# A change to a kernel

A Trainium2 kernel in raw Bass. Each change is traced through the code before it is run; then its result is given, and at the end why.

## The inputs

From the reference program:

~~~python
kernel_name = 'mk_vit_tower_d2_tok_img1024_r4_e839d7'
~~~

The reference program's inputs, by name, type and shape:

~~~text
x: float32 [16, 3, 96, 96]
L0_tok_ln1_w: float32 [768]
L0_tok_ln1_b: float32 [768]
L0_tok_lin_w: float32 [768, 256]
L0_tok_lin_b: float32 [256]
L0_tok_ln2_w: float32 [256]
L0_tok_ln2_b: float32 [256]
L0_tok_pos_embedding: float32 [1, 37, 256]
L0_tok_cls_token: float32 [1, 1, 256]
L0_attn_Wq: float32 [256, 256]
L0_attn_bq: float32 [256]
L0_attn_Wkv: float32 [32, 256]
L0_attn_bkv: float32 [32]
L0_attn_Wo: float32 [256, 256]
L0_attn_bo: float32 [256]
L0_ffn_gate_w: float32 [256, 8]
L0_ffn_gate_bias: float32 [8]
L0_ffn_w_gate: float32 [8, 256, 128]
L0_ffn_w_up: float32 [8, 256, 128]
L0_ffn_w_down: float32 [8, 128, 256]
L0_ffn_sw_gate: float32 [256, 256]
L0_ffn_sw_up: float32 [256, 256]
L0_ffn_sw_down: float32 [256, 256]
L1_attn_Wq: float32 [256, 256]
L1_attn_bq: float32 [256]
L1_attn_Wk: float32 [256, 256]
L1_attn_Wv: float32 [256, 256]
L1_attn_bv: float32 [256]
L1_attn_Wo: float32 [256, 256]
L1_attn_bo: float32 [256]
L1_attn_lna_w: float32 [256]
L1_attn_lnc_w: float32 [16]
L1_attn_lnd_w: float32 [16]
L1_attn_Wlq: float32 [16, 16]
L1_attn_blq: float32 [16]
L1_attn_Wlk: float32 [16, 16]
L1_attn_blk: float32 [16]
L1_attn_Wlv: float32 [16, 16]
L1_attn_blv: float32 [16]
L1_attn_temp: float32 []
L1_attn_threshold: float32 []
L1_attn_factor: float32 []
L1_ffn_w_gate: float32 [768, 256]
L1_ffn_w_up: float32 [768, 256]
L1_ffn_w_down: float32 [256, 768]
~~~

## The kernel

This version passes the check below. Parts that the changes do not touch are left out, as marked.

~~~python
from contextlib import ExitStack
import concourse.bass as bass
from concourse import mybir
F32 = mybir.dt.float32
ALU = mybir.AluOpType
ACT = mybir.ActivationFunctionType
AX = mybir.AxisListType
P = 128
B = 16
NG = 6
T = NG * NG + 1
PS = 16
# ... lines 13 to 17 left out
NT = B * T
TT = 5
LAST = NT - (TT - 1) * P
NP = TT * P
CB = B // 2
CH = CB * T
KW = NH * T
G3 = 3 * T
QROWS = 4 * 2 * NH * T + 48
RT = 5
SLOTS = CB + 1
R = 2 * NH * T
NE = 8
EI = 128
NX = NE + 2
FI = 768
FC = FI // P
FN = FC * NT
# ... lines 36 to 42 stand in the diff
SM = HD ** -0.5
MAGIC = 1.5 * 2.0 ** 23
QA = 32767.0
QWT = 7.0
TINY = 1e-12
# ... lines 48 to 53 stand in the diff
N_CONSTS = 1
N_COLS = 3 + 4 + 3
N_SMALL_W = 3 + 3 + 1
N_ATTN_W = 6 + 1 + 1
PK = 2 * NC
PV = NC * PS * PS
DA = D + 1 + NG
POOL_CHUNKS = (4, 5)
TR = T + 2
def fills():
    def channel(c, gs=range(2)):
        f.extend((("xp", 2 * c + half, g), "act") for g in gs for half in range(2))
    f = [(("ln",), "act")]
    f.extend((("ad", t), "act") for t in range(TT))
# ... lines 68 to 75 left out
    f.extend((("y", t), "dve") for t in range(TT))
    f.extend((("wT", n), "act") for n in ("q0", "o0"))
# ... lines 78 to 82 left out
    f.extend((("xT", 0, i), "act") for i in (1, 2))
# ... lines 84 to 87 left out
    f.extend((("S", u, j), "dve") for u in range(2) for j in range(4))
    f.append((("v0",), "values"))
    for u in range(2):
        f.extend((("PT", u, t), "act" if u == 0 or t % 2 == 0 else "dve") for t in range(RT))
        f.extend((("PV", u, g), "act") for g in range(2))
    f.extend((("wo", 0, j), "dve") for j in range(3))
    f.extend((key, "act") for key in (("pw", 0), ("wc", "q"), ("pw", 1), ("wc", 1), ("wc", 2), ("wc", 3), ("cst",)))
    for i in range(3):
        f.append((("xT", 1, i), "act"))
    f.extend((("lg", c), "act") for c in range(2))
# ... lines 98 to 111 left out
    f.extend((("nc", "k", 1, u), "act") for u in us)
# ... lines 113 to 116 left out
    f.extend((("fw", n), "act") for n in (2, 3, 4, 5))
    f.append((("wT", "o1"), "act"))
    f.extend((("nc", "k", 2, u), "act") for u in us)
    f.extend((("vt", u), "act") for u in us)
    for a in (1, 2, 3):
# ... lines 122 to 124 left out
        if a == 1:
            f.extend((("vr", 0, j), "dve") for j in range(4))
            f.extend((("vr", 1, j), "act" if j < 2 else "dve") for j in range(4))
        else:
            f.extend((("out", a - 1, u), "act") for u in us)
        if a == 2:
            f.extend((("xT", 3, i), "late") for i in (1, 2))
        f.extend((("fPT", a, u), "act") for u in us)
        if a == 1:
            f.extend((("nv", 2, u), "act") for u in us)
# ... lines 135 to 138 left out
        f.extend((("O", a, u), "dve") for u in us)
        if a == 1:
            f.append((("nc", "k", 3, 1), "act"))
        f.extend((("OT", a, u), "dve") for u in us)
        if a < 3:
            f.extend((("nc", "q", a + 1, u), "dve") for u in us)
        if a == 1:
            f.extend((("nv", 3, u), "act") for u in us)
    f.extend((("out", 3, u), "dve") for u in us)
    f.append((("wo", 1, 0), "dve"))
    f.extend((("fw", n), "act") for n in range(6, 9))
    f.append((("xT", 3, 0), "act"))
    f.append((("mx", 0), "dve"))
# ... lines 152 to 158 stand in the diff
FILL = {key: n for n, (key, _) in enumerate(FILLS)}
assert len(FILL) == len(FILLS)
ROOTS = ["image", *(("embedded", t) for t in range(2))]
for _t in range(2, TT):
    ROOTS.extend((("placed", _t - 2), ("embedded", _t)))
ROOTS.extend(("placed", _t) for _t in range(TT - 2, TT))
ROOTS.extend(("ffn", "latent", "late", "first"))
ROOT = {key: n + 1 for n, key in enumerate(ROOTS)}
XN_LATENT, XN_LATE = 2 * TT, 2 * TT + 2
XN_FIRST = XN_LATE + TT - 2
NTH = {}
for _who in ("act", "dve", "rates", "values", "late"):
    for _n, _key in enumerate(k for k, w in FILLS if w == _who):
# ... lines 172 to 177 left out
def build(nc, i, out):
    with ExitStack() as ctx:
        def sb(name, *shape):
            return ctx.enter_context(nc.sbuf_tensor(name, list(shape), F32))
        def sem(name):
            return ctx.enter_context(nc.semaphore(name))
        QK = CB * KW
        VX = 6 * 3 * 2 * 2 * HD
        XI = NC * PS * NG * PS
        BIG = XI + PK * NT + 3 * KD * NE * EI
        big = sb("big", P, BIG)
        small = sb("small", P, 2 * VX + 3 * FC * D)
        probs = big[:, 0:2 * RT * SLOTS * T].rearrange("p (u t s k) -> p u t s k", u=2, t=RT, s=SLOTS)
        assert 2 * RT * SLOTS * T <= 2 * QK
        vals = small[:, 0:VX].rearrange("p (g s h d) -> p g s h d", g=6, s=3, h=2)
        at = [0]
        def cut(region, n):
            at[0] += n
            return region[:, at[0] - n:at[0]]
        img = cut(big, XI)
        patT = cut(big, PK * NT).rearrange("p (k t) -> p k t", k=PK)
        patT_bt = patT.rearrange("p k (t b) -> p k b t", b=B)
        w_eg = cut(big, KD * NE * EI).rearrange("p (k e i) -> p k e i", k=KD, e=NE)
        w_eu = cut(big, KD * NE * EI).rearrange("p (k e i) -> p k e i", k=KD, e=NE)
        w_sg = cut(big, KD * D).rearrange("p (k i) -> p k i", k=KD)
        w_su = cut(big, KD * D).rearrange("p (k i) -> p k i", k=KD)
        k_two, k_three = (cut(big, KD * D).rearrange("p (k n) -> p k n", k=KD) for _ in range(2))
        assert at[0] <= BIG and at[0] - 2 * KD * D >= KD * B * P * 3
        at[0] = 2 * QK
        w_ed = cut(big, NE * D).rearrange("p (e n) -> p e n", e=NE)
        w_sd = cut(big, KD * D).rearrange("p (k n) -> p k n", k=KD)
        assert at[0] <= XI + PK * NT
        at[0] = 0
        fkeys = [cut(big, KD * B * P).rearrange("p (u m h k) -> p u m h k", u=2, m=B, h=NH) for _ in range(3)]
        at[0] = 0
        gate = cut(big, FC * NT)
# ... lines 214 to 220 stand in the diff
        raw.update({n: cut(small, KD * D).rearrange("p (o i) -> p o i", o=KD) for n in ("v1", "o1", "q1", "k1")})
        at[0] = 2 * VX
        fraw = [cut(small, FC * D) for _ in range(3)]
        assert PK * D == FC * D and 2 * VX + FC * D >= at[0] - 2 * FC * D
# ... lines 225 to 230 stand in the diff
        att = sb("att", P, KD * NP)
        attT = att[:, :].rearrange("p (k t) -> p k t", k=KD)
        wT = {n: sb("wT_" + n, P, KD, D) for n in raw}
        composed = {"q": wT["q1"], 1: wT["k1"], 2: k_two, 3: k_three}
        wkvT = sb("wkvT", P, KD, 2, HD)
        fT = [sb("fT0", P, KD, FI), sb("fT1", P, KD, FI), sb("fT2", P, FC, D)]
        patches = [v[0:96, :, :].rearrange("p a b -> p (a b)").rearrange("p (n e) -> p n e", n=NG) for v in fT]
        qT = sb("qT", P, QROWS)
        qT_bth = qT[:, 0:4 * R].rearrange("p (b t h) -> p h b t", b=4, h=2 * NH)
        kT = sb("kT", P, 2, 2 * T)
# ... lines 241 to 251 left out
        at[0] = 0
        ln_rows = cut(cur, PV // 2)[0:4, :]
        mean_row, c_row = cut(cur, D), cut(cur, D)
        ln_cols = cut(cur, 4 * NC).rearrange("p (c v k) -> p c v k", c=NC, v=2)
        col_sums = cut(cur, D)
        ln_spread = cut(cur, PK * P).rearrange("p (k m) -> p k m", k=PK)
        of_group = cut(cur, TT * NG).rearrange("p (t w) -> p t w", t=TT)
        rtok = cut(cur, TT)
        hid = cur[:, 0:3 * NT].rearrange("p (n t) -> p n t", n=3)
# ... lines 261 to 270 left out
        silu = cen_all[:, 0:2 * HP].rearrange("p (c t) -> p c t", c=2)
# ... lines 272 to 277 left out
        token_of = rsd_all[0:TR, 0:NT].rearrange("p (t b) -> p b t", b=B)
# ... lines 279 to 337 left out
        bs = sb("bs", P, 3, FC * NB)
        bi = sb("bi", P, 3, FC * NB)
        mx = sb("mx", P, 8)
        gmx = sb("gmx", P, 8)
        part = sb("part", P, 2 * FC)
        qs = sb("qs", P, 6, 2)
# ... lines 344 to 386 left out
        image_rows_ready = sem("image_rows_ready")
        fw_ready = sem("fw_ready")
        mx_ready = sem("mx_ready")
        wl8_ready = sem("wl8_ready")
        gate_on_grid = sem("gate_on_grid")
        temps_ready = sem("temps_ready")
        temps_rooted = sem("temps_rooted")
        sig_done = sem("sig_done")
        up_scaled = sem("up_scaled")
        x_scaled = sem("x_scaled")
# ... lines 397 to 402 stand in the diff
        q_bias_ready = sem("q_bias_ready")
        constants_ready = sem("constants_ready")
        def filled(eng, key):
            eng.wait_ge(bank_filled, FILL[key] + 1)
        def emptied(eng, key):
            who, nth = NTH[key]
            eng.wait_ge(emptied_by[who], nth)
        def bank_of(key):
            return banks[FILL[key] % 8]
        def take(eng, key):
            filled(eng, key)
            return bank_of(key)
# ... lines 415 to 420 left out
        def _(sp):
# ... lines 422 to 432 left out
            for n, name in enumerate(("lq", "lk", "lv")):
# ... lines 434 to 451 left out
            for k in range(KD):
                rows = slice(k * P, (k + 1) * P)
# ... lines 454 to 461 left out
            for n, name in enumerate(("w_gate", "w_up")):
                sp.dma_start(fraw[n].rearrange("p (o i) -> p o i", o=FC),
# ... lines 464 to 473 left out
        def _(pool):
            links = [0]
            def link(ins):
                links[0] += 1
                ins.then_inc(pool_chain, 1)
                pool.wait_ge(pool_chain, links[0])
# ... lines 480 to 493 left out
            pool.memset(magic_c[:, 0:1], MAGIC)
            pool.memset(magic_c[:, 1:2], -MAGIC)
# ... lines 496 to 509 left out
            pool.tensor_copy(image_of[:, 0:NT].rearrange("p (t b) -> p b t", b=B)[:, :, 1:T].rearrange("p b (g w) -> p b g w", g=NG),
# ... lines 511 to 520 left out
            for k in POOL_CHUNKS:
                v = lin_w[:, k, :]
                link(pool.tensor_scalar(v, v, ln_cols[:, k // 2, 0, k % 2:k % 2 + 1], 1.0, ALU.mult, ALU.mult))
                pool.tensor_tensor(v, v, mean_row, ALU.subtract).then_inc(weights_centred_pool, 1)
# ... lines 525 to 527 left out
            for t in range(TT - 2):
                pool.wait_ge(rstd_ready, ROOT["placed", t])
                pool.tensor_scalar(xn[:, t, :], h[:, t, :], mv[:, t, 0:1], rstd[:, t:t + 1],
                                   ALU.subtract, ALU.mult).then_inc(xn_by_pool, 1)
# ... lines 532 to 556 left out
            bv, blv, blk, bq = slice(0, 2), slice(2, 3), slice(3, 4), slice(4, 6)
# ... lines 558 to 599 left out
        def _(act):
            links = [0]
            def link(ins):
                links[0] += 1
                ins.then_inc(act_chain, 1)
                act.wait_ge(act_chain, links[0])
            def empty(ins):
                ins.then_inc(emptied_by["act"], 1)
            for n, name in enumerate(("L0_tok_ln1_w", "L0_tok_ln1_b")):
# ... lines 609 to 615 left out
            def inverse_root(rows, cols, scale=1.0, bias=eps_c):
                roots[0] += 1
                act.wait_ge(var_ready, roots[0])
                link(act.activation(var[0:rows, cols], mv[0:rows, cols, 1], ACT.Ln, scale=scale, bias=bias[0:rows, 0:1]))
                act.activation(rstd[0:rows, cols], var[0:rows, cols], ACT.Exp, scale=-0.5).then_inc(rstd_ready, 1)
            act.preload_act_table_set("natural_log_exp_and_others")
            def channel(c, gs=range(2)):
                for g in gs:
                    for k in (2 * c, 2 * c + 1):
                        b = take(act, ("xp", k, g))
                        empty(act.copy(patch_columns(k, g), patches_turned(b)))
            b = take(act, ("ln",))
            empty(act.copy(ln_cols.rearrange("p c v k -> p (c v k)"), b[:, 0:4 * NC]))
            for t in range(TT):
                b = take(act, ("ad", t))
                empty(act.copy(addend[:, t, :], b[:, 0:DA]))
            channel(0)
            b = take(act, ("cs",))
            empty(act.copy(col_sums, b[:, 0:D]))
# ... lines 635 to 639 left out
            inverse_root(96, slice(0, NG))
            channel(2)
            def attn_weight(n):
                b = take(act, ("wT", n))
                empty(act.copy(wT[n].rearrange("p k o -> p (k o)"), b[:, :]))
            def powers(n):
                b = take(act, ("pw", n))
                empty(act.copy(wlT[:, 5 + 3 * n:8 + 3 * n, :].rearrange("p m n -> p (m n)"), b[:, 0:3 * P]))
# ... lines 648 to 650 left out
            def root_of(of, t):
                inverse_root(LAST if (of, t) == ("embedded", TT - 1) else P, slice(t, t + 1))
# ... lines 653 to 658 left out
            empty(act.copy(wkvT.rearrange("p k n d -> p (k n d)"), b[:, 0:4 * HD]))
            def turned(n, scales=None, js=range(3)):
                for j in js:
                    b = take(act, ("xT", n, j))
                    tiles = 2 if j < 2 else 1
                    for k in range(KD):
                        dst = xT[:, k, 2 * j * P:(2 * j + tiles) * P].rearrange("p (t c) -> p t c", c=P)
                        src = b[:, 0:tiles * D].rearrange("p (t k c) -> p t k c", k=KD, c=P)[:, :, k, :]
                        if scales is None:
                            ins = act.copy(dst, src)
# ... lines 669 to 672 left out
            def tokens_turned(j):
                b = take(act, ("xT", 0, j))
                tiles, ts = (2, 2 * P // B) if j < 2 else (1, LAST // B)
                for k in range(KD):
                    dst = xT[:, k, 0:NT].rearrange("p (b t) -> p t b", t=T)[:, 2 * j * P // B:2 * j * P // B + ts, :]
                    if j < 2:
                        ins = act.copy(dst.rearrange("p (m t) b -> p m t b", m=tiles),
                                       b[:, :].rearrange("p (m k t b) -> p k m t b", m=tiles, k=KD, b=B)[:, k])
                    else:
                        ins = act.copy(dst, b[:, k * P:k * P + LAST].rearrange("p (t b) -> p t b", b=B))
# ... lines 683 to 685 left out
            empty(act.copy(bqh[:, :], b[:, 0:2 * NH]))
# ... lines 687 to 690 left out
            for g in range(1, 6, 2):
# ... lines 692 to 695 left out
                for x in range(min(3, 2 * NH - 3 * g)):
                    n = 3 * g + x
                    ins = act.activation(qT_bth[:, n], b[:, x * 4 * T:(x + 1) * 4 * T].rearrange("p (b t) -> p b t", b=4),
                                         ACT.Identity, bias=bqh[:, n:n + 1])
# ... lines 700 to 704 left out
            def probs_turned(u, t):
                b = take(act, ("PT", u, t))
                n = min(P, R - t * P)
                empty(act.copy(probsT[u][:, :, t * P:t * P + n], b[0:G3, 0:3 * P].rearrange("p (g r) -> p g r", g=3)[:, :, 0:n]))
            def heads_out(u, g):
                b = take(act, ("PV", u, g))
                m = CB * u + 4 * g
                empty(act.copy(attT[:, :, 0:NT].rearrange("p i (t b) -> p b i t", b=B)[:, m:m + 4],
# ... lines 713 to 730 left out
            def weight_turned(n):
                w, j = n // 3, n % 3
                b = take(act, ("fw", n))
                if w < 2:
                    empty(act.copy(fT[w][:, :, j * D:(j + 1) * D], b[:, :].rearrange("p (k o) -> p k o", k=KD)))
                else:
                    empty(act.copy(fT[2][:, 2 * j:2 * j + 2, :], b[:, :].rearrange("p (c o) -> p c o", c=2)))
# ... lines 738 to 742 left out
            inverse_root(P, slice(0, TT))
            composed_weights(3)
            b = take(act, ("cst",))
            empty(act.copy(cst_parts.rearrange("p s v -> p (s v)"), b[:, 0:6 * len(CONSTANT_OF)]))
            turned(1)
            for c in range(2):
                b = take(act, ("lg", c))
                empty(act.copy(logits[:, c * NP // 2:(c + 1) * NP // 2], b[0:NE, 0:NP // 2]))
            b = take(act, ("lgT",))
            empty(act.activation(sc.rearrange("p t e -> p (t e)"), b[:, 0:TT * NE], ACT.Sigmoid))
            for e in range(NX + 1):
                if e < NX:
                    for c in range(2):
# ... lines 756 to 758 left out
                        empty(act.activation(silu[:, c, :], b[:, 0:HP], ACT.Silu))
            act.preload_act_table_set("natural_log_exp_and_others")
            inverse_root(P, slice(0, 2), 1.0 + EPS, eps2_c)
# ... lines 762 to 769 left out
            def keys_squared_(a, u):
                b = take(act, ("nc", "k", a, u))
                bias = c_keys[:, a - 1:a]
                if a > 1:
                    act.activation(cen[:, KEYS[a, u] - 2, :], b[:, 0:CF], ACT.Identity, bias=bias)
# ... lines 775 to 777 left out
            def keys_root(a, u):
# ... lines 779 to 784 left out
                act.activation(v, v, ACT.Exp, scale=-0.5).then_inc(keys_rooted, 1)
# ... lines 786 to 794 left out
            def queries_root(a):
# ... lines 796 to 801 left out
                act.activation(v, v, ACT.Exp, scale=-0.5).then_inc(q_rooted, 1)
# ... lines 803 to 805 left out
            def fprobs_turned(a, u):
# ... lines 807 to 811 left out
                for f in range(KD):
                    ins = act.copy(fprobsT[:, u, TF + f * CF:TF + (f + 1) * CF].rearrange("p (b c) -> p b c", b=CB)[:, :, 0:TF],
                                   b[:, 0:CF].rearrange("p (b f t) -> p b f t", b=CB, f=KD)[:, :, f, :])
                empty(ins)
            def next_base(a, u):
                for f in range(KD):
                    ins = act.activation(q_base[:, u, f * P:(f + 1) * P].rearrange("p (b t) -> p b t", t=TF),
                                         padded(queries_n, u)[:, f * CB:(f + 1) * CB, :], ACT.Identity, bias=c_into_q[:, a - 1, f:f + 1])
                ins.then_inc(q_base_ready, 1)
            def passed(a, u):
                b = take(act, ("out", a, u))
                for f in range(KD):
                    ins = act.activation(pass_out[a - 1][:, u, f * P:(f + 1) * P], b[:, f * P:(f + 1) * P], ACT.Identity,
# ... lines 825 to 838 left out
            inverse_root(P, slice(2, TT))
            for u in us:
                b = take(act, ("vt", u))
                empty(act.copy(v_tok[:, u, :], b[:, 0:CF]))
            for a in (1, 2, 3):
# ... lines 844 to 849 left out
                if a == 1:
                    for j in range(2):
                        b = take(act, ("vr", 1, j))
                        empty(act.copy(fvalsT[:, 1, 4 * j:4 * j + 4, :].rearrange("p m c -> p (m c)"), b[:, :]))
# ... lines 854 to 862 left out
                if a == 2:
                    for j in (1, 2):
                        b = take(act, ("xT", 3, j))
                        tiles = 2 if j < 2 else 1
                        act.copy(xT[:, :, 2 * j * P:(2 * j + tiles) * P].rearrange("p k (t c) -> p k t c", c=P),
# ... lines 868 to 877 left out
                weight_turned(n)
            inverse_root(P, slice(0, 2))
            act.preload_act_table(ACT.Sigmoid)
            act.wait_ge(x_scaled, 1)
            b = take(act, ("xT", 3, 0))
            empty(act.activation(xT[:, :, 0:2 * P].rearrange("p k (t c) -> p k t c", c=P),
                                 b[:, :].rearrange("p (t k c) -> p k t c", k=KD, c=P),
                                 ACT.Identity, scale=qs[:, 0, 1:2], bias=magic_c[:, 0:1]))
            for o in range(FC):
                if o == FC - 1:
# ... lines 888 to 912 stand in the diff
            def link(ins):
                links[0] += 1
                ins.then_inc(dve_chain, 1)
                dve.wait_ge(dve_chain, links[0])
            def mark(ins):
                links[0] += 1
                ins.then_inc(dve_chain, 1)
                return links[0]
            def after(n):
                dve.wait_ge(dve_chain, n)
            def empty(ins):
                ins.then_inc(emptied_by["dve"], 1)
# ... lines 925 to 933 left out
            def make_table():
                dve.wait_ge(tokens_ready, 1)
                dve.tensor_reduce(table[0:TR, D + 1:DA], ident[0:TR, 1:T].rearrange("p (g w) -> p w g", g=NG), AX.X, ALU.add)
# ... lines 937 to 941 left out
            def layer_norm(n, stats, between=None, each=None, first_tile=0):
# ... lines 943 to 948 left out
                for t in range(TT):
                    dve.tensor_scalar(xn[:, t, :], h[:, t, :], mv[:, t, 0:1], rstd[:, t:t + 1],
                                      ALU.subtract, ALU.mult).then_inc(xn_ready, 1)
# ... lines 952 to 982 left out
            def centred_weights(k):
                dve.scalar_tensor_tensor(out=lin_w[:, k, :], in0=lin_w[:, k, :], scalar=ln_cols[:, k // 2, 0, k % 2:k % 2 + 1],
                                         in1=mean_row, op0=ALU.mult, op1=ALU.subtract).then_inc(weights_centred, 1)
# ... lines 986 to 1010 left out
            link(dve.tensor_reduce(rtok, of_group, AX.X, ALU.add))
# ... lines 1012 to 1033 left out
            def embedded_statistics(t):
                emptied(dve, ("y", t))
                return mark(dve.bn_stats(st[0:rows_of(t), TT + t, :], h[0:rows_of(t), t, :]))
            def embedded_variance(t, given):
                after(given)
# ... lines 1039 to 1041 left out
            def normed(t):
                n = rows_of(t)
                dve.wait_ge(rstd_ready, ROOT["embedded", t])
                dve.scalar_tensor_tensor(out=h[0:n, t, :], in0=h[0:n, t, :], scalar=mv[0:n, t, 0:1],
                                         in1=r_ln2w[0:n, :], op0=ALU.subtract, op1=ALU.mult)
                return mark(dve.tensor_tensor(masked[0:n, t:t + 1], rstd[0:n, t:t + 1], addend[0:n, t, D:D + 1], ALU.mult))
            def placed(t, given):
                n = rows_of(t)
                after(given)
                return mark(dve.scalar_tensor_tensor(out=h[0:n, t, :], in0=h[0:n, t, :], scalar=masked[0:n, t:t + 1],
                                                     in1=addend[0:n, t, 0:D], op0=ALU.mult, op1=ALU.add))
            def placed_statistics(t, given):
                after(given)
                return mark(dve.bn_stats(st[:, t, :], h[:, t, :]))
            def placed_variance(t, given):
                after(given)
# ... lines 1058 to 1076 left out
            for t in (TT - 2, TT - 1):
                dve.wait_ge(rstd_ready, ROOT["placed", t])
                dve.tensor_scalar(xn[:, t, :], h[:, t, :], mv[:, t, 0:1], rstd[:, t:t + 1],
                                  ALU.subtract, ALU.mult).then_inc(xn_ready, 1 if t == TT - 1 else TT - 1)
# ... lines 1081 to 1097 left out
            link(dve.tensor_reduce(image_rows16[:, :, :], ident.rearrange("p (j s k) -> p s k j", j=4, s=2), AX.X, ALU.add))
# ... lines 1099 to 1119 left out
            def scores(u, j):
                b = take(dve, ("S", u, j))[:, 0:RT * 2 * T].rearrange("p (t s k) -> p t s k", t=RT, s=2)
                link(dve.tensor_reduce(row_max[:, u, j], b, AX.X, ALU.max))
                empty(dve.tensor_tensor(probs[:, u, :, 2 * j:2 * j + 2, :], b,
                                        row_max[:, u, j].unsqueeze(3).to_broadcast([P, RT, 2, T]), ALU.subtract))
            def row_sums(u, j):
                dve.wait_ge(exp_done, 4 * u + j + 1)
                link(dve.tensor_reduce(row_sum[:, u, j], probs[:, u, :, 2 * j:2 * j + 2, :], AX.X, ALU.add))
# ... lines 1128 to 1137 left out
            for g in range(0, 6, 2):
                b = take(dve, ("q0", g))
                ns = slice(3 * g, 3 * g + 3)
# ... lines 1141 to 1166 left out
            def dequantise(w, step):
                v = fraw[w].rearrange("p (n k) -> p n k", k=BLK)
                s_ = bs[:, w, :].unsqueeze(2).to_broadcast([P, FC * NB, BLK])
                i_ = bi[:, w, :].unsqueeze(2).to_broadcast([P, FC * NB, BLK])
                if step == 0:
                    dve.wait_ge(ffn_in, 48)
                    link(dve.tensor_reduce(bs[:, w, :], v, AX.X, ALU.max, apply_absolute_value=True))
# ... lines 1174 to 1178 left out
                elif step == 3:
                    link(dve.tensor_scalar(fraw[w], fraw[w], MAGIC, MAGIC, ALU.add, ALU.subtract))
# ... lines 1181 to 1191 left out
            def top2(values, rank, n):
                other = values.unsqueeze(2).to_broadcast([P, TT, n, n])
                own = values.unsqueeze(3).to_broadcast([P, TT, n, n])
                ga, gb = cmpa[:, :, 0:n, 0:n], cmpb[:, :, 0:n, 0:n]
                dve.tensor_tensor(ga, other, own, ALU.is_gt)
                link(dve.tensor_tensor(gb, other, own, ALU.is_equal))
                link(dve.tensor_tensor(gb, gb, low[:, 0:n, 0:n].unsqueeze(1).to_broadcast([P, TT, n, n]), ALU.mult))
                link(dve.tensor_tensor(ga, ga, gb, ALU.add))
                link(dve.tensor_reduce(rank, ga, AX.X, ALU.add))
# ... lines 1201 to 1209 left out
            link(dve.tensor_reduce(den, route[:, :, :], AX.X, ALU.add))
# ... lines 1211 to 1214 left out
            def hidden(e):
                for c in range(2):
# ... lines 1217 to 1220 left out
                    empty(dve.tensor_tensor(hid[:, e % 3, c * HP:(c + 1) * HP], silu[:, c, :], b[:, 0:HP], ALU.mult))
# ... lines 1222 to 1253 left out
            def normalised(t):
                dve.tensor_scalar(xn[:, t, :], h[:, t, :], mv[:, t, 0:1], rstd[:, t:t + 1],
                                  ALU.subtract, ALU.mult).then_inc(xn_ready, 1)
            def row_maximum(t):
                return dve.tensor_reduce(part[:, t:t + 1], xn[:, t, :], AX.X, ALU.max, apply_absolute_value=True)
# ... lines 1259 to 1288 left out
            def keys_over_heads(a, u):
                lo = POOL_HEADS[a - 1]
                dve.tensor_tensor(fkeys[a - 1][:, u, :, lo:NH, :],
                                  keys_n[:, u, 0:CF].rearrange("p (m k) -> p m k", m=B).unsqueeze(2).to_broadcast([P, B, NH - lo, TF]),
                                  k_w[:, a - 1, lo:NH].unsqueeze(1).unsqueeze(3).to_broadcast([P, B, NH - lo, TF]),
# ... lines 1294 to 1299 left out
            def convergence():
                b = take(dve, ("df",))
                empty(dve.tensor_scalar(dfs[:, 1:2], b[:, 0:1], 1.0 / (NT * D), None, ALU.mult))
# ... lines 1303 to 1315 left out
            def keys_normed(u):
                dve.wait_ge(keys_rooted, u + 1)
                b = bank_of(("nc", "k", 1, u))
# ... lines 1319 to 1324 left out
            def softmax_into(a, u):
# ... lines 1326 to 1329 left out
                link(dve.tensor_reduce(fmax[:, u, :], b, AX.X, ALU.max))
                link(dve.tensor_tensor(v, b, fmax[:, u, :].unsqueeze(2).to_broadcast([P, B, TF]), ALU.subtract))
# ... lines 1332 to 1338 left out
            for a in (1, 2, 3):
# ... lines 1340 to 1354 left out
                if a == 3:
# ... lines 1356 to 1358 left out
                    link(dve.tensor_tensor(d[:, :, :], pass_out[1][:, :, :], d[:, :, :], ALU.subtract))
                    dve.tensor_reduce(dfs[:, 0:1], d[:, :, :], AX.XY, ALU.add, apply_absolute_value=True).then_inc(df_ready, 1)
                for u in us:
                    dve.wait_ge(fexp_done, 2 * (a - 1) + u + 1)
                    v = fprobs[:, u, :].rearrange("p (n k) -> p n k", k=TF)
                    link(dve.tensor_reduce(fsum[:, u, :], v, AX.X, ALU.add))
# ... lines 1365 to 1413 left out
            def scale_from(n, unit):
                b = take(dve, ("mx", n))
                empty(dve.tensor_reduce(gmx[:, n:n + 1], b[:, 0:P], AX.X, ALU.max))
                emptied(dve, ("mx", n))
                if unit is None:
                    link(dve.tensor_scalar(qs[:, n, 0:1], gmx[:, n:n + 1], 1.0 / QA, TINY, ALU.mult, ALU.max))
                    return dve.reciprocal(qs[:, n, 1:2], qs[:, n, 0:1])
                link(dve.tensor_scalar(qs[:, n, 0:1], gmx[:, n:n + 1], unit_qa[:, n:n + 1], TINY, ALU.mult, ALU.max))
                link(dve.reciprocal(qs[:, n, 1:2], qs[:, n, 0:1]))
                return dve.tensor_tensor(qs[:, n, 1:2], qs[:, n, 1:2], unit, ALU.mult)
            def unit_over_range(n, unit):
# ... lines 1425 to 1438 stand in the diff
            dve.wait_ge(x_scaled, 1)
            for j in (1, 2):
                emptied(dve, ("xT", 3, j))
            link(dve.tensor_scalar(x_later, x_later, qs[:, 0, 1:2], MAGIC, ALU.mult, ALU.add))
            dve.tensor_scalar(x_later, x_later, MAGIC, None, ALU.subtract).then_inc(x_integers, 1)
            emptied(dve, ("xT", 3, 0))
# ... lines 1445 to 1456 stand in the diff
            up_part = keys_n[:, 0, 0:8]
# ... lines 1458 to 1468 stand in the diff
            maximum(1, 2 * FC)
# ... lines 1470 to 1539 stand in the diff
                empty(dve.scalar_tensor_tensor(out=h[0:n, t, :], in0=b[0:n, 0:D], scalar=qs[0:n, 4, 0:1], in1=h[0:n, t, :],
                                               op0=ALU.mult, op1=ALU.add))
        @block.tensor
        def _(pe):
            at_fill = [0]
            def opened(key):
                emptied(pe, FILLS[FILL[key] - 8][0])
                return bank_of(key)
            def fill(key):
                n = FILL[key]
                assert n == at_fill[0], key
# ... lines 1551 to 1559 left out
            def product(out_, pairs):
                for n, (a_, b_) in enumerate(pairs):
                    ins = pe.matmul(out_, a_, b_, start=(n == 0), stop=(n == len(pairs) - 1))
# ... lines 1563 to 1595 left out
            for v, key in enumerate((("mr",), ("cr",))):
# ... lines 1597 to 1600 left out
            def small_matrices():
# ... lines 1602 to 1607 left out
                for m, (n, c_) in enumerate(mats):
# ... lines 1609 to 1612 left out
            def small_biases():
# ... lines 1614 to 1616 left out
                for m, (n, c_) in enumerate(((0, cc_), (1, cc_), (2, ci), (1, ci))):
# ... lines 1618 to 1623 left out
            def embedding(t, ks):
                b = bank_of(("y", t))
# ... lines 1626 to 1661 left out
            def powers(n):
                b = fill(("pw", n))
                for m, (left, right) in enumerate(((nk, KEY_POWER[n]), (nv, (OWN, TWICE)[n]), (nv, (q_, INTO_Q[0])[n]))):
# ... lines 1665 to 1673 left out
            def turn(n, ready, awake=0, js=range(3)):
                for j in js:
                    b = fill(("xT", n, j))
                    if j == js[0]:
                        keep_awake(b, awake)
                    for t in range(2 * j, min(2 * j + 2, TT)):
# ... lines 1680 to 1683 left out
                        for k in range(KD):
                            at_ = (t % 2) * D + k * P
                            ins = pe.transpose(b[:, at_:at_ + P], xn[:, t, k * P:(k + 1) * P], ident[:, :])
                    full(ins)
            def columns(key, w, cols_, ready=None):
# ... lines 1689 to 1693 left out
                n = cols_.stop - cols_.start
                full(product(b[:, 0:n], [(w(k), xT[:, k, cols_]) for k in range(KD)]))
# ... lines 1696 to 1698 left out
            turn(0, 0, awake=2, js=(1, 2))
            emptied(pe, ("wkvT",))
            emptied(pe, ("xT", 0, 2))
            xq = xT[:, :, 0:NT].rearrange("p k (u c) -> p k u c", u=2)
            def by_quadrant(b, at_, w, m=2 * HD):
                for k in range(KD):
                    for j in range(4):
                        ins = pe.matmul(b[32 * j:32 * j + m, at_:at_ + 4 * T].rearrange("p (u c) -> p u c", u=2),
# ... lines 1707 to 1718 left out
            def values_of_tokens():
                b = fill(("v0",))
                for u in range(2):
                    for g in range(3):
                        rows = (3 if g < 2 else 2) * T
                        at_ = CH * u + G3 * g
                        ins = product(b[0:rows, (3 * u + g) * HD:(3 * u + g + 1) * HD],
                                      [(xT[:, k, at_:at_ + rows], wkvT[:, k, 1, :]) for k in range(KD)])
                full(ins)
            def attention_scores(u):
                bs_ = [fill(("S", u, j)) for j in range(4)]
                for t in range(RT):
                    for s in range(2):
                        for j in range(4):
                            rows = slice(32 * j, 32 * j + HD)
# ... lines 1734 to 1749 left out
            def attention_values(u):
# ... lines 1751 to 1754 left out
                for x in range(2):
                    b = fill(("PV", u, x))
                    for m in range(4):
                        g, s = divmod(4 * x + m, 3)
                        for h_ in range(2):
                            for q in range(4):
                                at_ = (2 * q + h_) * T
                                ins = pe.matmul(b[32 * q:32 * q + 32, m * 2 * T:(m + 1) * 2 * T].rearrange("p (i t) -> p i t", i=2),
                                                vals[0:G3, 3 * u + g, s, h_, :], by_half[:, g, :, at_:at_ + T],
# ... lines 1764 to 1811 left out
            for n, m in enumerate(CONSTANT_OF):
# ... lines 1813 to 1826 left out
            def down(e):
                parts = [(e % 3, w_ed[:, e, :])] if e < NE else [(e % 3, w_sd[:, 0, :]), ((e + 1) % 3, w_sd[:, 1, :])]
                emptied(pe, ("u", e if e < NE else e + 1, 1))
                for j in range(3):
                    b = fill(("d", e, j))
                    for t in range(2 * j, min(2 * j + 2, TT)):
                        rows = P if t < TT - 1 else LAST
                        ins = product(b[0:rows, (t % 2) * D:(t % 2 + 1) * D],
                                      [(hid[:, s_, t * P:t * P + rows], w) for s_, w in parts])
                    full(ins)
            for e in range(NX + 1):
                if e < NX:
                    for c in range(2):
                        cols_ = slice(c * HP, (c + 1) * HP)
                        if e < NE:
                            columns(("g", e, c), lambda k: w_eg[:, k, e, :], cols_)
                            columns(("u", e, c), lambda k: w_eu[:, k, e, :], cols_)
                        else:
                            part_ = slice((e - NE) * P, (e - NE + 1) * P)
                            columns(("g", e, c), lambda k: w_sg[:, k, part_], cols_)
                            columns(("u", e, c), lambda k: w_su[:, k, part_], cols_)
# ... lines 1848 to 1873 left out
            def values_by_key(u, js):
                for j in js:
                    b = fill(("vr", u, j))
                    rows = slice(32 * j, 32 * j + 32)
# ... lines 1878 to 1978 left out
                    for u in us:
                        variance(3, u)
            for u in us:
                emptied(pe, ("OT", 3, u))
                heads_through(3, u, THRICE)
            for u in us:
                emptied(pe, ("out", 3, u))
            project(1, wT["o1"], (0,))
            for n in range(6, 9):
                weight_turned(n)
# ... lines 1989 to 1995 stand in the diff
            for o in range(FC):
                for c in range(2):
                    columns(("ga", o, c), lambda k: fT[0][:, k, o * P:(o + 1) * P], slice(c * HP, (c + 1) * HP),
                            2 if (o, c) == (0, 0) else None)
            maximum(1, awake=4)
            for c, (lo, hi) in enumerate(UC):
                b = fill(("up", c))
                at_ = lo
                while at_ < hi:
                    o, t = divmod(at_, NT)
                    n = min(hi - at_, NT - t)
                    ins = product(b[:, at_ - lo:at_ - lo + n],
# ... lines 2008 to 2015 stand in the diff
                if t == 0:
                    keep_awake(b, 4)
                for o in range(FC):
                    if o == 0:
                        pe.wait_ge(o_ready, t + 2 if t else 1)
                    if t == 0 and o == FC // 2:
                        pe.wait_ge(o_ready, 2)
                    ins = pe.matmul(b[0:rows, 0:D], gate[:, o * NT + t * P:o * NT + t * P + rows], fT[2][:, o, :],
                                    start=(o == 0), stop=(o == FC - 1))
                full(ins)
# ... lines 2026 to 2049 left out
~~~

## The check

Each version is built for the chip and then run in the instruction-level simulator with its race detector on. The run must end, and the outputs must be finite and agree with the reference within bounds. A version can fail by a data race, a semaphore race, a deadlock, NaN or inf, wrong values, a read of memory that it has not written, or a refusal by the build. The simulator fills memory that was never written with NaN and refuses most reads of bytes that still belong to an earlier tile. The race detector takes semaphore waits and drains, with what follows from them, as order. Queue order serves between TensorE's matmuls and transposes, except in the row-tile case below; on another engine it does not order a compute instruction's write after an earlier compute instruction's read, whatever the distance. It also counts as data races, when nothing orders them, two engines on one PSUM bank and 32-partition quadrant, reads included; two matmuls from different row tiles of one tiling mode into one bank and quadrant; and two Pool instructions in which different Q7 cores both read or both write the same 16 partitions, the cores being counted from each operand's start partition. A wait on an engine's compute instruction covers its earlier compute instructions. Most reads of SBUF or PSUM bytes last written under another tensor's name are refused, padding included.

## Change 1, to the kernel above

~~~diff
--- before.py
+++ after.py
@@ -36,7 +36,7 @@
 UC = [(c, min(c + 512, FN)) for c in range(0, FN, 512)]
 PARTS = [(c, min(c + 1024, FN)) for c in range(0, FN, 1024)]
 SIG_STEPS = 65536.0
-I32, U16 = mybir.dt.int32, mybir.dt.uint16
+I32, U16, BF16 = mybir.dt.int32, mybir.dt.uint16, mybir.dt.bfloat16
 BLK = 32
 NB = D // BLK
 EPS = 1e-5
@@ -48,6 +48,7 @@
 HP = NT // 2
 TF = 2 * NH
 CF = B * TF
+MAXIMA = (0, 1, 3, 2, 4)
 DEQUANTISE = [()] + [tuple((k // 5, k % 5) for k in range(5 * e // 3, 5 * (e + 1) // 3)) for e in range(9)] + [()]
 KSCALE = HD ** -0.25
 POOL_HEADS = (2, 5, 5)
@@ -152,7 +153,7 @@
     f.extend((("ga", o, c), "act") for o in range(FC) for c in range(2))
     f.append((("mx", 1), "dve"))
     f.extend((("up", c), "act") for c in range(len(UC)))
-    f.extend((("mx", n), "dve") for n in (2, 3, 4))
+    f.extend((("mx", n), "dve") for n in MAXIMA[2:])
     f.extend((("dn", t), "dve") for t in range(TT))
     return f
 FILLS = fills()
@@ -214,7 +215,9 @@
         up = cut(big, FC * NT)
         sig = cut(big, FC * NT)
         sig_int = cut(big, FC * NT // 2).bitcast(U16)
-        gate_int, up_int, silu_int = (v.bitcast(I32) for v in (gate, up, sig))
+        sign_up = cut(big, FC * NT // 2).bitcast(BF16)
+        assert at[0] <= BIG
+        gate_int, up_mag, silu_mag = (v.bitcast(I32) for v in (gate, up, sig))
         at[0] = 0
         raw = {n: cut(small, KD * D).rearrange("p (o i) -> p o i", o=KD) for n in ("q0", "o0")}
         raw_kv = cut(small, D)
@@ -225,6 +228,10 @@
         lin_w = fraw[2].rearrange("p (k n) -> p k n", k=PK)
         at[0] = 0
         fvalsT = cut(small, KD * B * P).rearrange("p (u m n) -> p u m n", u=2, m=B)
+        at[0] = 0
+        gate_abs = cut(small, FC * NT)
+        gate_mag = gate_abs.bitcast(I32)
+        sign_gate = cut(small, FC * NT // 2).bitcast(BF16)
         h = sb("h", P, TT, D)
         xn = sb("xn", P, TT, D)
         xT = sb("xT", P, KD, NP)
@@ -397,6 +404,10 @@
         x_integers = sem("x_integers")
         silu_scaled = sem("silu_scaled")
         silu_on_grid = sem("silu_on_grid")
+        last_up_on_grid = sem("last_up_on_grid")
+        up_seen = sem("up_seen")
+        gate_copied = sem("gate_copied")
+        first_up_copied = sem("first_up_copied")
         o_ready = sem("o_ready")
         df_ready = sem("df_ready")
         scales_in_use = sem("scales_in_use")
@@ -888,25 +899,34 @@
                     act.wait_ge(mx_ready, 2)
                 for c in range(2):
                     b = take(act, ("ga", o, c))
-                    empty(act.copy(gate[:, o * NT + c * HP:o * NT + (c + 1) * HP], b[:, 0:HP]))
+                    at_ = o * NT + c * HP
+                    act.copy(gate[:, at_:at_ + HP], b[:, 0:HP]).then_inc(gate_copied, 1)
+                    empty(act.activation(sign_gate[:, at_:at_ + HP], b[:, 0:HP], ACT.Sign))
             b = take(act, ("up", 0))
-            empty(act.copy(up[:, 0:512], b[:, :]))
-            emptied(act, ("up", 0))
+            act.activation(up[:, 0:512], b[:, :], ACT.Abs).then_inc(first_up_copied, 1)
+            empty(act.activation(sign_up[:, 0:512], b[:, :], ACT.Sign))
             for n, (lo, hi) in enumerate(PARTS):
                 act.wait_ge(gate_on_grid, n + 1)
                 link(act.activation(sig[:, lo:hi], gate_int[:, lo:hi], ACT.Sigmoid, scale=qs[:, 1, 0:1]))
                 act.activation(sig_int[:, lo:hi], sig[:, lo:hi], ACT.Identity, scale=SIG_STEPS).then_inc(sig_done, 1)
+            def up_signs(c):
+                lo, hi = UC[c]
+                act.wait_ge(up_seen, c)
+                return act.activation(sign_up[:, lo:hi], take(act, ("up", c))[:, 0:hi - lo], ACT.Sign)
+            for c in range(1, len(UC) - 2):
+                up_signs(c)
+            act.wait_ge(silu_scaled, 1)
+            for lo, hi in PARTS:
+                act.activation(silu_mag[:, lo:hi], sig[:, lo:hi], ACT.Identity, scale=qs[:, 3, 1:2]).then_inc(silu_on_grid, 1)
             act.wait_ge(up_scaled, 1)
-            for c, (lo, hi) in enumerate(UC):
-                b = up[:, lo:hi] if c == 0 else take(act, ("up", c))[:, 0:hi - lo]
-                ins = act.activation(up_int[:, lo:hi], b, ACT.Identity, scale=qs[:, 2, 1:2])
-                if c == 0:
-                    link(ins)
+            for c, (lo, hi) in enumerate(UC[1:], 1):
+                ins = act.activation(up_mag[:, lo:hi], bank_of(("up", c))[:, 0:hi - lo], ACT.Abs, scale=qs[:, 2, 1:2])
+                if c < len(UC) - 2:
+                    empty(ins)
                 else:
-                    empty(ins)
-            act.wait_ge(silu_scaled, 1)
-            for lo, hi in PARTS[1:]:
-                act.activation(silu_int[:, lo:hi], sig[:, lo:hi], ACT.Identity, scale=qs[:, 3, 1:2]).then_inc(silu_on_grid, 1)
+                    ins.then_inc(last_up_on_grid, 1)
+            for c in range(len(UC) - 2, len(UC)):
+                empty(up_signs(c))
         @block.vector
         def _(dve):
             links = [0]
@@ -1425,14 +1445,10 @@
                 return dve.tensor_scalar(unit_qa[:, n:n + 1], unit, 1.0 / QA, None, ALU.mult)
             def scale(n):
                 return qs[:, n, 0:1]
-            def on_grid(v, n):
-                return dve.tensor_scalar(v, v, qs[:, n, 1:2], MAGIC, ALU.mult, ALU.add)
-            def integers(v):
-                return dve.tensor_scalar(v, v, MAGIC, None, ALU.subtract)
             def part_maximum(n, v):
                 return dve.tensor_reduce(part[:, n:n + 1], v, AX.X, ALU.max, apply_absolute_value=True)
-            def maximum(n, cols_):
-                dve.tensor_reduce(mx[:, n:n + 1], part[:, 0:cols_], AX.X, ALU.max).then_inc(mx_ready, 1)
+            def maximum(n, cols_, parts=part):
+                dve.tensor_reduce(mx[:, n:n + 1], parts[:, 0:cols_], AX.X, ALU.max).then_inc(mx_ready, 1)
             maximum(0, TT)
             scale_from(0, None).then_inc(x_scaled, 1)
             x_first, x_later = xT[:, :, 0:2 * P], xT[:, :, 2 * P:NT]
@@ -1445,12 +1461,16 @@
             dve.tensor_scalar(x_first, x_first, MAGIC, None, ALU.subtract).then_inc(x_integers, 1)
             unit_over_range(1, scale(0))
             link(unit_over_range(2, scale(0)))
+            def without_sign(o, c):
+                cols_ = slice(o * NT + c * HP, o * NT + (c + 1) * HP)
+                return dve.tensor_scalar(gate_mag[:, cols_], gate_int[:, cols_], 0x7FFFFFFF, None, ALU.bitwise_and)
             def gate_maxima(o):
                 for c in range(2):
                     if o == FC - 1:
                         v = take(dve, ("ga", o, c))[:, 0:HP]
                     else:
-                        emptied(dve, ("ga", o, c))
+                        dve.wait_ge(gate_copied, 2 * o + c + 1)
+                        without_sign(o, c)
                         v = gate[:, o * NT + c * HP:o * NT + (c + 1) * HP]
                     ins = part_maximum(2 * o + c, v)
                 return ins
@@ -1458,11 +1478,20 @@
             def up_maximum(c):
                 lo, hi = UC[c]
                 if c == 0:
-                    emptied(dve, ("up", 0))
+                    dve.wait_ge(first_up_copied, 1)
                     v = up[:, lo:hi]
                 else:
                     v = take(dve, ("up", c))[:, 0:hi - lo]
-                return dve.tensor_reduce(up_part[:, c:c + 1], v, AX.X, ALU.max, apply_absolute_value=True)
+                ins = dve.tensor_reduce(up_part[:, c:c + 1], v, AX.X, ALU.max, apply_absolute_value=True)
+                if c:
+                    ins.then_inc(up_seen, 1)
+            def part_of(buf, n):
+                lo, hi = PARTS[n]
+                return buf[:, lo:hi]
+            def scaled(out_, v, n):
+                return dve.tensor_scalar(out_, v, qs[:, n, 1:2], None, ALU.mult)
+            def product_and_top(n, out_, a_, b_):
+                return dve.tensor_tensor_reduce(out_, a_, b_, 1.0, 0.0, ALU.mult, ALU.max, part[:, n:n + 1])
             for o in range(FC):
                 ins = gate_maxima(o)
             link(ins)
@@ -1470,70 +1499,63 @@
             link(scale_from(1, scale(0)))
             for lo, hi in PARTS:
                 if hi > (FC - 1) * NT:
-                    emptied(dve, ("ga", FC - 1, 1))
-                dve.tensor_scalar(gate_int[:, lo:hi], gate[:, lo:hi], qs[:, 1, 1:2], None, ALU.mult).then_inc(gate_on_grid, 1)
+                    dve.wait_ge(gate_copied, 2 * FC)
+                scaled(gate_int[:, lo:hi], gate[:, lo:hi], 1).then_inc(gate_on_grid, 1)
             link(dve.tensor_scalar(qs[:, 5, 0:1], scale(1), 1.0 / SIG_STEPS, None, ALU.mult))
             unit_over_range(3, qs[:, 5, 0:1])
-            up_maximum(0)
-            def gated(n):
-                lo, hi = PARTS[n]
+            dve.wait_ge(gate_copied, 2 * FC)
+            for c in range(2):
+                without_sign(FC - 1, c)
+            for n in range(len(PARTS)):
+                made = mark(scaled(part_of(gate_mag, n), part_of(gate_abs, n), 1))
+                up_maximum(n)
+                after(made)
                 dve.wait_ge(sig_done, n + 1)
-                return dve.tensor_tensor(sig[:, lo:hi], sig_int[:, lo:hi], gate_int[:, lo:hi], ALU.mult)
-            def part_of(buf, n):
-                lo, hi = PARTS[n]
-                return buf[:, lo:hi]
-            made = mark(gated(0))
-            up_maximum(1)
+                made = mark(product_and_top(n, part_of(sig, n), part_of(sig_int, n), part_of(gate_mag, n)))
             after(made)
-            part_maximum(0, part_of(sig, 0))
-            up_maximum(2)
-            made = mark(gated(1))
-            up_maximum(3)
-            after(made)
-            part_maximum(1, part_of(sig, 1))
-            made = mark(gated(2))
+            maximum(3, len(PARTS))
             up_maximum(4)
-            after(made)
-            part_maximum(2, part_of(sig, 2))
-            made = mark(gated(3))
-            up_maximum(5)
-            link(up_maximum(6))
-            dve.tensor_reduce(mx[:, 2:3], up_part[:, 0:len(UC)], AX.X, ALU.max).then_inc(mx_ready, 1)
-            after(made)
-            link(part_maximum(3, part_of(sig, 3)))
-            maximum(3, len(PARTS))
+            scale_from(3, qs[:, 5, 0:1]).then_inc(silu_scaled, 1)
+            for c in (5, 6):
+                up_maximum(c)
+            dve.wait_ge(up_seen, 6)
+            maximum(2, len(UC), up_part)
             scale_from(2, scale(0)).then_inc(up_scaled, 1)
             dve.wait_ge(up_scaled, 1)
-            scale_from(3, qs[:, 5, 0:1]).then_inc(silu_scaled, 1)
             dve.wait_ge(silu_scaled, 1)
-            def multiplied(n):
-                emptied(dve, ("up", min(2 * n + 1, len(UC) - 1)))
-                return dve.tensor_tensor(part_of(gate, n), part_of(silu_int, n), part_of(up_int, n), ALU.mult)
-            dve.tensor_tensor(qs[:, 5, 1:2], scale(3), scale(2), ALU.mult)
-            grid = mark(dve.tensor_scalar(part_of(silu_int, 0), part_of(sig, 0), qs[:, 3, 1:2], None, ALU.mult))
+            of_first = mark(scaled(up_mag[:, 0:512], up[:, 0:512], 2))
+            link(dve.tensor_tensor(qs[:, 5, 1:2], scale(3), scale(2), ALU.mult))
+            unit_over_range(4, qs[:, 5, 1:2])
             for n in range(len(PARTS)):
+                dve.wait_ge(silu_on_grid, n + 1)
+                if n < len(PARTS) - 2:
+                    emptied(dve, ("up", 2 * n + 1))
+                else:
+                    dve.wait_ge(last_up_on_grid, n - 1)
                 if n == 0:
-                    after(grid)
-                else:
-                    dve.wait_ge(silu_on_grid, n)
-                made = mark(multiplied(n))
-                if n == 0:
-                    unit_over_range(4, qs[:, 5, 1:2])
-                else:
-                    ins = part_maximum(n - 1, part_of(gate, n - 1))
-                after(made)
-            link(part_maximum(len(PARTS) - 1, part_of(gate, len(PARTS) - 1)))
+                    after(of_first)
+                made = mark(product_and_top(n, part_of(gate, n), part_of(silu_mag, n), part_of(up_mag, n)))
+            after(made)
             maximum(4, len(PARTS))
             link(scale_from(4, qs[:, 5, 1:2]))
+            def signed_by_gate(at_):
+                v, lo, hi, t = at_
+                sign = sign_gate.rearrange("p (o t) -> p o t", o=FC)[:, lo:hi, t * P:min((t + 1) * P, NT)]
+                return dve.scalar_tensor_tensor(out=v.bitcast(I32), in0=v, scalar=qs[:, 4, 1:2], in1=sign, op0=ALU.mult, op1=ALU.mult)
+            def signed_by_up(at_):
+                v, lo, hi, t = at_
+                sign = sign_up.rearrange("p (o t) -> p o t", o=FC)[:, lo:hi, t * P:min((t + 1) * P, NT)]
+                return dve.tensor_tensor(v, v.bitcast(I32), sign, ALU.mult)
             pieces = [(0, FC // 2, 0), (FC // 2, FC, 0)] + [(0, FC, t) for t in range(1, TT)]
-            pieces = [gate.rearrange("p (o t) -> p o t", o=FC)[:, lo:hi, t * P:min((t + 1) * P, NT)] for lo, hi, t in pieces]
-            made = mark(on_grid(pieces[0], 4))
-            for n, v in enumerate(pieces):
+            pieces = [(gate.rearrange("p (o t) -> p o t", o=FC)[:, lo:hi, t * P:min((t + 1) * P, NT)], lo, hi, t) for lo, hi, t in pieces]
+            emptied(dve, ("up", len(UC) - 1))
+            made = mark(signed_by_gate(pieces[0]))
+            for n, at_ in enumerate(pieces):
                 of_this = made
                 if n + 1 < len(pieces):
-                    made = mark(on_grid(pieces[n + 1], 4))
+                    made = mark(signed_by_gate(pieces[n + 1]))
                 after(of_this)
-                integers(v).then_inc(o_ready, 1)
+                signed_by_up(at_).then_inc(o_ready, 1)
             for t in range(TT):
                 n = rows_of(t)
                 b = take(dve, ("dn", t))
@@ -1989,7 +2011,7 @@
             def maximum(n, awake=0):
                 b = fill(("mx", n))
                 keep_awake(b, awake)
-                pe.wait_ge(mx_ready, n + 1)
+                pe.wait_ge(mx_ready, MAXIMA.index(n) + 1)
                 full(pe.transpose(b[:, 0:P], mx[:, n:n + 1].to_broadcast([P, P]), ident[:, :]))
             turn(3, XN_FIRST, awake=8, js=(0,))
             maximum(0)
@@ -2008,8 +2030,8 @@
                                   [(fT[1][:, k, o * P:(o + 1) * P], xT[:, k, t:t + n]) for k in range(KD)])
                     at_ += n
                 full(ins)
-            for n in (2, 3, 4):
-                maximum(n, awake=18 if n == 4 else 0)
+            for n in MAXIMA[2:]:
+                maximum(n, awake=12 if n == 4 else 0)
             for t in range(TT):
                 rows = P if t < TT - 1 else LAST
                 b = fill(("dn", t))
~~~

### Trace

1. The diff, hunk by hunk.
- Constants: a BF16 name, and `MAXIMA = (0, 1, 3, 2, 4)`.
- Fills: `mx` 2, 3, 4 become 3, 2, 4.
- `big`: adds `sign_up`, 1776 words after `sig_int`; `up_int` and `silu_int` become `up_mag` and `silu_mag`.
- `small`: adds `gate_abs`/`gate_mag` (3552 words) and `sign_gate` (1776 words) from offset 0.
- Semaphores: `last_up_on_grid`, `up_seen`, `gate_copied`, `first_up_copied`.
- ScalarE: copies gate and its sign; takes |up| and its sign; silu scaling moves ahead of the up scaling.
- VectorE helpers: `on_grid` and `integers` go; `maximum` takes `parts`.
- VectorE gate part: `without_sign`, with waits on `gate_copied`.
- VectorE up part: `up_seen`, `scaled`, `product_and_top`.
- VectorE main part: scale 3 before scale 2, fused products, signs applied at the end.
- TensorE: waits on `MAXIMA.index(n) + 1`; 12 awake matmuls instead of 18.

2. Sizes. T = 37, NT = 592, FC = 6, FN = 3552, HP = 296, D = 256. UC has 7 chunks, the last 3072..3552. PARTS has 4: 0..1024, ..2048, ..3072, ..3552.
`big`: BIG = 4608 + 3552 + 6144 = 14304 words. gate, up and sig take 10656, `sig_int` 1776, `sign_up` 1776: 14208. This fits, 96 words (384 bytes) below the end.
`small`: 2·1152 + 4608 = 6912, and 5328 are used.

3. Do the new views overwrite live data? `sign_up` at 12432..14208 lies over `w_sg`, `w_su`, `k_two` and `k_three`, all operands of earlier matmuls. ScalarE writes it after `take(act, ("up", 0))`, and a wait on TensorE covers its earlier instructions. `gate_abs` and `sign_gate` at 0..5328 lie over `fvalsT`, `fraw[0]` and `fraw[1]`, also read by TensorE before any `ga` fill. `gate_abs` is written only behind `gate_copied`, itself behind the `ga` fill. `fraw[2]` starts at 5376 and is untouched. No hazard here.

4. Fill and semaphore counts. Number `ga` g..g+11, mx1 g+12, up0..up6 g+13..g+19, mx3 g+20, mx2 g+21, mx4 g+22. Banks recycle after 8: mx2 waits on up0, mx4 on up1, dn0 on up2, dn4 on up6. ScalarE empties up0 at its Sign, up1..up4 at the Abs, then up5 and up6 in `empty(up_signs(c))`: the order of FILLS. VectorE calls `scale_from` in the order 1, 3, 2, 4, and mx increments come 0, 1, 3, 2, 4; TensorE waits for 3 at mx3, 4 at mx2, 5 at mx4. All agree.

5. Is there a cycle? mx3 needs the four gate products, which need `sig_done`; ScalarE posts those four before its first wait on `up_seen`. VectorE posts `up_seen` 1..3 in its loop, 4 after it, 5 and 6 after `silu_scaled`. ScalarE's early signs need only up to 4. Then `silu_scaled`, then `up_scaled`, are met by VectorE without waiting on those ScalarE instructions. mx4 needs up1 emptied, which follows `up_scaled`. No cycle.

6. PSUM sharing. Does ScalarE read a `ga` or `up` bank while VectorE does? For o = 5 ScalarE waits `mx_ready` 2, after VectorE's reduction. For up c = 1 to 4 it waits `up_seen` c, posted by VectorE's reduction of that chunk; for c = 5 and 6 its first read, the Abs, waits `up_scaled`, which VectorE posts after its own wait on `up_seen` 6. up0 is read by ScalarE alone, VectorE taking the SBUF copy behind `first_up_copied`. Closed.

7. Reads then writes on VectorE. `without_sign` for o < 5 reads `gate_int`, and the in-place `scaled(gate_int...)` writes it later; `link(ins)` after the `gate_maxima` loop waits in between. `part` is rewritten by the second product loop after `maximum(3)` read it; the waits on `silu_scaled` and `up_scaled` cover that. `up_mag[:, 0:512]` follows the same waits after `up_maximum(0)`.

8. Does `without_sign` read a float gate for every o? It computes `gate_int & 0x7FFFFFFF` into `gate_mag`. The Trainium skill says bit-vector mode passes raw bits and an immediate is a raw 32-bit pattern, so the result is |gate| only while those bytes hold fp32. For o = 0..4 the call stands in `gate_maxima`, before scaling: fp32, correct.
For o = 5 the branch reads PSUM and makes no call. The call comes later:
`for c in range(2): without_sign(FC - 1, c)`.
Ahead of it stands the loop `scaled(gate_int[:, lo:hi], gate[:, lo:hi], 1).then_inc(gate_on_grid, 1)`. Since `gate_int` is `gate.bitcast(I32)`, that loop replaces the bytes by int32 integers, for columns 2960..3552 as well (PARTS 2 and 3, after `gate_copied` 12). The link on `qs[:, 5, 0:1]` makes the write surely complete before `without_sign`.

9. Values then, for columns 2960..3552. Gate integers span about -32767..32767, the unit being the maximum over QA. A positive 5 stays 0x00000005. A negative -5 is 0xFFFFFFFB, masked 0x7FFFFFFB; -32767 is 0xFFFF8001, masked 0x7FFF8001. Each negative one has exponent bits all ones and a nonzero mantissa.
The next reader is `scaled(part_of(gate_mag, n), part_of(gate_abs, n), 1)`, with `gate_abs` read as fp32. In trip n = 0 (0..1024) and n = 1 the columns are right. In n = 2, columns 2960..3072 read NaN for every negative gate and a subnormal for every positive one; n = 3 reads such values throughout. Gate values are a matmul output, so both signs occur. Can anything restore them? No line rewrites `gate_abs` from fp32 for o = 5, and the product with `sig_int` uses this `gate_mag`.

10. After that the NaN is converted to int32 by the output dtype. The Trainium skill does not say what that conversion yields, so the final output might be finite yet wrong; positive gates of the last 128-row chunk become about 0 in any case. Either way the last of the six feature blocks is lost.

11. The remaining places. part 0 waits for up1 and `of_first`, part 1 for up3, parts 2 and 3 for `last_up_on_grid` 1 and 2 (up5, up6). `signed_by_up` waits for up6's Sign. These hold. The signature of `tensor_tensor_reduce` is not shown and stays open.

12. Weighing. Synchronisation, counts and space hold. The certain fault, on every schedule, is step 8: the sign of the last gate block is masked after it has become an integer. The first consequence is an fp32 read of NaN patterns in the scaling of part 2, so the forecast is NaN on the way; finite wrong values rank second, should the conversion absorb the NaN unreported.

Verdict before the run: it produces NaN or inf (chance of passing: 4 in 100).

### Result

The version produced NaN or inf.

~~~text
NonfiniteError: small has 7455 nan elements, 5.687713623046875%
~~~

## Trying a fix

Steps 8 and 9 found it. `small` with 7455 NaN at 5.6877% means 131072 elements, 128 by 1024: the read of part 2. Its columns 2960..3072 hold 14336 values, about half negative. The mask must precede the in-place scaling, with a wait between.

~~~diff
--- before.py
+++ after.py
@@ -1497,4 +1497,7 @@
             link(ins)
             maximum(1, 2 * FC)
+            dve.wait_ge(gate_copied, 2 * FC)
+            for c in range(2):
+                without_sign(FC - 1, c)
             link(scale_from(1, scale(0)))
             for lo, hi in PARTS:
@@ -1504,7 +1507,4 @@
             link(dve.tensor_scalar(qs[:, 5, 0:1], scale(1), 1.0 / SIG_STEPS, None, ALU.mult))
             unit_over_range(3, qs[:, 5, 0:1])
-            dve.wait_ge(gate_copied, 2 * FC)
-            for c in range(2):
-                without_sign(FC - 1, c)
             for n in range(len(PARTS)):
                 made = mark(scaled(part_of(gate_mag, n), part_of(gate_abs, n), 1))
~~~

The last block is now masked while it is fp32, and `link(scale_from(1, scale(0)))` completes both masks before `gate_int` is overwritten or `gate_abs` is read. The earlier wait closes no cycle: ScalarE's last gate copies need only `mx_ready` 2, which `maximum(1, 2 * FC)` posts before it. Counts and space stay the same. The risk left is a later fault that the NaN hid, in the fused products or the signs. Chance of passing: 84 in 100.

The patched version passed the check.

The pass confirms that masking the last block while it is fp32 cures the fault; the patched version was not run on a chip. It gives up an overlap: the scaling of parts 0 and 1 now waits for ScalarE's last gate copies, so the later `gate_copied` wait in that loop is redundant. The forecast's "need only `mx_ready` 2" is short: those copies also `take(act, ("ga", o, c))`, fills that VectorE has already taken.

## Why change 1 failed

The rule comes from the code: `gate_int` is `gate.bitcast(I32)`, so the mask gives |gate| only while those bytes hold fp32. Before the change the sign was not split off: the signed integers went into the products, so no such order was needed. A chip would be harmed too: by the raw-bit masking that a skill page describes, positive gates of the last block come to about 0.

The trace in hindsight. The forecast was right. Steps 8 and 9 decided it, by the real cause. Step 10's doubt about converting NaN is settled for the simulator: NaN is reported before a finite wrong value could count. How a chip converts those NaNs was not run.

The pass of the patched version answers, for build and simulator, step 11's open point on `tensor_tensor_reduce`. The trace named no second fault, and the run showed none. Step 2's sums use constants in left-out lines; B·T = 592 and FI / P = 6 follow from printed ones.

To carry over. Where a bit operation strips the sign through an integer view of a float buffer, check for every block, the specially treated last one included, that it reads those bytes while they hold floats, not after an in-place conversion to integers.
